# A change to a kernel

A Trainium2 kernel in raw Bass. Each change is traced through the code before it is run; then its result is given, and at the end why.

## The inputs

From the reference program:

~~~python
kernel_name = 'mk_hybrid_d2_jaxref_r8_fc8d51'
~~~

The reference program's inputs, by name, type and shape:

~~~text
L0_attn_a_x: float32 [1, 2048, 128]
L0_attn_a_W_DQ: float32 [128, 32]
L0_attn_a_W_UQ: float32 [32, 128]
L0_attn_a_W_QR: float32 [32, 64]
L0_attn_a_W_DKV: float32 [128, 32]
L0_attn_a_W_UK: float32 [32, 128]
L0_attn_a_W_UV: float32 [32, 128]
L0_attn_a_W_KR: float32 [128, 4]
L0_attn_a_W_O: float32 [128, 128]
L0_attn_b_W_write: float32 [128, 128]
L0_attn_b_W_read: float32 [128, 128]
L0_attn_b_decay: float32 []
L0_attn_b_log_alpha: float32 []
L0_ffn_index_b: int32 [256]
L0_ffn_index_t: int32 [256]
L0_ffn_sw1: float32 [64, 128]
L0_ffn_sb1: float32 [64]
L0_ffn_sw2: float32 [64, 128]
L0_ffn_sb2: float32 [64]
L0_ffn_sw3: float32 [128, 64]
L0_ffn_sb3: float32 [128]
L0_ffn_s_ln_g: float32 [64]
L0_ffn_s_ln_b: float32 [64]
L0_ffn_sg_w: float32 [1, 128]
L0_ffn_sg_b: float32 [1]
L0_ffn_eg_w: float32 [8, 128]
L0_ffn_eg_b: float32 [8]
L0_ffn_exp_bias: float32 [8]
L0_ffn_ew1: float32 [8, 64, 128]
L0_ffn_eb1: float32 [8, 64]
L0_ffn_ew2: float32 [8, 64, 128]
L0_ffn_eb2: float32 [8, 64]
L0_ffn_ew3: float32 [8, 128, 64]
L0_ffn_eb3: float32 [8, 128]
L0_ffn_sel_ln_g: float32 [64]
L0_ffn_sel_ln_b: float32 [64]
L1_attn_a_Wq: float32 [1024, 128]
L1_attn_a_Wk: float32 [1024, 128]
L1_attn_a_Wv: float32 [1024, 128]
L1_attn_a_Wo: float32 [128, 1024]
L1_attn_a_bo: float32 [128]
L1_attn_b_W_qkv: float32 [384, 128]
L1_attn_b_W_out: float32 [128, 128]
L1_ffn_gate_w: float32 [8, 128]
L1_ffn_gate_bias: float32 [8]
L1_ffn_w1: float32 [8, 256, 128]
L1_ffn_w2: float32 [8, 128, 256]
L1_ffn_w3: float32 [8, 256, 128]
L1_ffn_sw1: float32 [256, 128]
L1_ffn_sw2: float32 [128, 256]
L1_ffn_sw3: float32 [256, 128]
~~~

## The kernel

This version passes the check below. Parts that the changes do not touch are left out, as marked.

~~~python
import itertools
from contextlib import ExitStack
import numpy as np
import concourse.bass as bass
from concourse import mybir
ACT = mybir.ActivationFunctionType
ALU = mybir.AluOpType
F32 = mybir.dt.float32
BF16 = mybir.dt.bfloat16
I32 = mybir.dt.int32
F32R = mybir.dt.float32r
AX = mybir.AxisListType
P = 128
S = 2048
T = S // P
G = 4
NB = 512
SPLIT = 4
XO = 4
EPS = 1e-5
STAGES = 8
NH, DH, DR, DL = 16, 8, 4, 32
DQK = DH + DR
# ... lines 24 to 26 left out
NE, FH, M = 8, 64, 256
CD = 64
NX, GI = 9, 256
PARTS = [(0, 0), (0, 1), (1, 0)]
ROWS = [0, 12, 24]
ROWN = 36
# ... lines 33 to 35 left out
        self.tensor, self.words, self.native, self.at = tensor, words, native, 0
    def reset(self):
        self.at = 0
    def take(self, *shape, dtype=None):
        n = int(np.prod(shape))
        words = n if dtype is not BF16 else n // 2
        view = self.tensor[:, self.at:self.at + words]
        self.at += words
        assert self.at <= self.words, (self.at, self.words)
        if dtype not in (None, self.native):
            view = view.bitcast(dtype)
        if len(shape) > 1:
            names = "abcde"[:len(shape)]
            view = view.rearrange(f"p ({' '.join(names)}) -> p {' '.join(names)}",
                                  **{c: n for c, n in zip(names, shape)})
        return view
def program(nc, I, out):
    ctx = ExitStack()
    with ctx:
        def sb(name, shape, dt=F32):
            return ctx.enter_context(nc.sbuf_tensor(name, shape, dt))
        def sem(name):
            return ctx.enter_context(nc.semaphore(name))
        pair = [ctx.enter_context(nc.psum_tensor(f"pair{i}", [P, 2, NB], F32)) for i in range(4)]
        bank = [pair[i // 2][:, i % 2, :] for i in range(8)]
        x = sb("x", [P, T, P])
        xn = sb("xn", [P, T, P])
        xnT = sb("xnT", [P, XO + S])
        ident = sb("ident", [P, P])
# ... lines 65 to 72 left out
        ROUND = 4 * S + 2 * WEIGHTS
        ARENA = 46500 - ROUND
        LATER_AT = 18804
        arena = Arena(sb("arena", [P, ARENA]), ARENA)
        rounded = Arena(sb("rounded", [P, ROUND], F32R), ROUND, F32R)
        xr = rounded.take(2, S)
# ... lines 79 to 95 left out
        def xtile(t):
            return slice(XO + P * t, XO + P * (t + 1))
# ... lines 98 to 132 left out
        def ln_low_group(pool, k, g):
            if k == 7 and g < G - 1:
                pool.wait_ge(g_whi, 3 + g + 1)
            else:
                pool.wait_ge(ln_xnT, 4 * k + g + 1)
            pool.tensor_tensor(xr[:, 1, NB * g:NB * (g + 1)], xnT[:, xcol(g)],
                               xr[:, 0, NB * g:NB * (g + 1)].bitcast(F32), ALU.subtract).then_inc(ln_lo, 1)
# ... lines 140 to 159 left out
        def ln_group_scalar(act, k, g, home=None, high=True):
# ... lines 161 to 164 left out
            act.activation(xnT[:, xcol(g)], home[:, :], ACT.Copy).then_inc(ln_xnT, 1)
# ... lines 166 to 171 left out
        arena.at = T * NH * 32
# ... lines 173 to 187 left out
        arena.at = fold_words
# ... lines 189 to 193 left out
        arena.at = mla_words
# ... lines 195 to 198 left out
        arena.at = mla_words
# ... lines 200 to 275 left out
        def mla_load(sp):
            sp.wait_ge(m_zeroed, 2)
            for half in range(2):
                cols = slice(S // 2 * half, S // 2 * (half + 1))
                for rows in (slice(0, 32), slice(64, 96)):
                    sp.dma_start(cosT[rows, cols], I["cosT"][rows, cols]).then_inc(a_cos[half], 16)
                    sp.dma_start(sinT[rows, cols], I["sinT"][rows, cols]).then_inc(a_cos[half], 16)
            sp.dma_start(m_wo, I["WO"]).then_inc(a_wo2, 16)
        def mla_sync(sp):
# ... lines 285 to 292 left out
            def back(g):
# ... lines 294 to 297 left out
                for side in range(2):
                    for c in range(3):
                        for i in range(2):
                            rows = 48 * (g % 2) + DQK * i
# ... lines 302 to 313 left out
        def rope_add(pool, rows, half, b):
            cols = slice(NB * b, NB * (b + 1))
            pool.tensor_tensor(z[rows, half, cols], z[rows, half, cols], ropes[rows, b % 2], ALU.add).then_inc(a_z, 1)
        def mla_gpsimd(pool, loop_hook):
# ... lines 318 to 323 left out
            for m, (kind, n, h) in enumerate(RING):
# ... lines 325 to 329 left out
                elif kind == "scores":
# ... lines 331 to 333 left out
                    if masked[n]:
                        pool.wait_ge(a_clip, clip_to[m])
                        pool.affine_select(out=pring[:, r, :, c:c + P], in_=pring[:, r, :, c:c + P],
                                           compare_op=ALU.is_ge, fill=0.0, base=0,
                                           pattern=[[0, 2], [1, P]], channel_multiplier=-1).then_inc(a_mask, 1)
                    if h == 1:
                        loop_hook(n)
        def mla_select_gpsimd(pool):
# ... lines 342 to 345 left out
            pool.affine_select(out=low, in_=low, compare_op=ALU.is_ge, fill=0.0, base=-ROWS[1],
                               pattern=[[-64, 2], [-DQK, 2]], channel_multiplier=1).then_inc(m_zeroed, 1)
            pool.wait_ge(m_zeroed, 4)
            pool.affine_select(out=low, in_=low, compare_op=ALU.is_ge, fill=0.0, base=ROWS[1] + DQK - 1,
                               pattern=[[64, 2], [DQK, 2]], channel_multiplier=-1).then_inc(m_zeroed, 1)
# ... lines 351 to 360 left out
        def mla_fold_scalar(act):
# ... lines 362 to 365 left out
            act.activation(m_wv, bank[2][:, 0:P], ACT.Copy).then_inc(a_folded, 1)
        def mla_scalar(act):
            def value_copy(g):
                act.wait_ge(a_v, g + 1)
                act.activation(vpad[:, 4 * g:4 * g + 4, :, 0:DH],
                               bank[6 + g % 2][:, :].rearrange("p (t h d) -> p t h d", t=4, h=NH),
                               ACT.Copy).then_inc(a_vcopied, 1)
# ... lines 373 to 376 left out
            for m, (kind, n, h) in enumerate(RING):
# ... lines 378 to 383 left out
                if kind == "turned":
                    act.activation(attnT, home[m][:, 0, :], ACT.Copy).then_inc(a_exp, 1)
                elif kind == "xnT":
                    act.activation(xnT[:, xcol(h)], home[m][:, 0, :], ACT.Copy).then_inc(a_exp, 1)
                elif kind == "scores":
# ... lines 389 to 393 left out
                    act.activation(pring[:, r % 6, :, c:NB], home[m][:, :, c:NB], ACT.Exp,
                                   scale=float(1.0 / np.sqrt(np.float32(DQK)))).then_inc(a_exp, 1)
# ... lines 396 to 400 left out
                else:
# ... lines 402 to 404 left out
                    act.activation(parts[0:CP, c % 2, :, 0, :], home[m][0:CP, :, :], ACT.Copy).then_inc(a_exp, 1)
# ... lines 406 to 408 left out
            act.activation(oT[:, 0], bank[7][:, :], ACT.Copy).then_inc(a_atc, 1)
            ffn_centred_scalar(act, 1)
        def mla_vector(dve):
# ... lines 412 to 430 left out
            for b in range(G):
# ... lines 432 to 434 left out
                rope(b, pair[b % 3]).then_inc(a_rope, 1)
# ... lines 436 to 441 left out
            def norm_block(j):
# ... lines 443 to 445 left out
                dve.reciprocal(rdenA[:, :].rearrange("p (i h) -> p i h", i=4), o[:, :, :, DH]).then_inc(a_rden, 1)
# ... lines 447 to 453 left out
            for m, (kind, n, h) in enumerate(RING):
# ... lines 455 to 482 left out
                elif kind == "compact":
                    c = compacts.index((kind, n, h))
                    dve.tensor_tensor(parts[0:CP, c % 2, :, 1, :], home[m][0:CP, :, :],
                                      parts[0:CP, c % 2, :, 0, :].bitcast(F32), ALU.subtract).then_inc(a_clip, 1)
# ... lines 487 to 504 left out
        def mla_fold_tensor(pe):
            pe.wait_ge(a_w, 64)
            pe.matmul(bank[0][:, 0:2 * HR], m_dqT[0:DL, :], m_qr2[0:DL, :]).then_inc(a_fold, 1)
            pe.transpose(bank[1][:, 0:DL], m_dkvT[0:DL, :], ident[0:DL, 0:DL]).then_inc(a_fold, 1)
            pe.matmul(bank[2][:, 0:P], m_dkvT[0:DL, :], m_uv[0:DL, :]).then_inc(a_fold, 1)
        def mla_tensor(pe):
# ... lines 511 to 545 left out
            def twist(m):
                _, _, b = RING[m]
                free(m)
                pe.matmul(home[m][0:64, 0, :], m_wab[:, 2, 0:64], xnT[:, xcol(b)]).then_inc(a_scores, 1)
            def prepare(m):
# ... lines 551 to 556 left out
                for side in range(2):
                    rows = slice(64 * side, 64 * side + 64)
# ... lines 559 to 583 left out
            def scores(n):
# ... lines 585 to 590 left out
                for h in range(2):
                    m = place[("scores", n, h)]
                    free(m)
                    for i in range(2):
                        rows = slice(64 * i, 64 * i + ROWN)
# ... lines 596 to 598 left out
            def values(n):
# ... lines 600 to 607 left out
                for head in range(4):
                    r = 2 * n + head // 2
                    ins = pe.matmul(bank[6 + j % 2][32 * head:32 * head + DH + 1, c:NB], vpad[:, kt, 4 * g + head, :],
                                    pring[:, r % 6, head % 2, c:NB], start=(kt == 0), stop=(n == last_unit[(g, qb)]),
                                    tile_position=(0, 32 * head))
# ... lines 613 to 683 left out
        arena.at = resid_words
        f_i1, f_i2 = arena.take(2, M + 2), arena.take(M + 2)
        arena.at = resid_words
        f_bt = arena.take(2, NE + 1, FH, dtype=BF16)
        arena.at = resid_words
# ... lines 689 to 835 left out
        def ffn_centred_scalar(act, part):
# ... lines 837 to 840 left out
            else:
                act.wait_ge(f_fold, 3)
                act.activation(f_w3[0:FH, 4, :], bank[5][0:FH, 0:P], ACT.Copy).then_inc(f_fold, 1)
# ... lines 844 to 859 left out
        def ffn_scalar(act, rep):
            act.wait_ge(f_gath, rep + 1)
            act.activation(f_xm, bank[4][:, 0:M], ACT.Copy).then_inc(f_xmc, 1)
# ... lines 863 to 880 left out
            for m in range(2):
# ... lines 882 to 887 left out
                act.activation(f_moe[:, m, :], bank[5 + 2 * m][:, P:2 * P], ACT.Copy).then_inc(f_moc, 1)
# ... lines 889 to 891 left out
        def ffn_vector(dve, rep):
# ... lines 893 to 937 left out
            dve.tensor_tensor(sc[:, LOG], bank[5][:, 0:2 * (NE + 1)].rearrange("p (m e) -> p m e", m=2),
                              f_bg.unsqueeze(1).broadcast_to([P, 2, NE + 1]), ALU.add).then_inc(f_lg, 1)
# ... lines 940 to 992 left out
        def ffn_gather(pe, rep, g):
# ... lines 994 to 999 left out
            if rep == 0 and g == 1:
                pe.wait_ge(f_fold, 2)
                pe.matmul(bank[5][0:FH, 0:P], f_mid[0:FH, 0:FH], f_w3[0:FH, 4, :])
                for kt in range(5):
                    rows = P if kt < 4 else FH
# ... lines 1005 to 1011 left out
        def ffn_tensor(pe, rep):
# ... lines 1013 to 1051 left out
            def turn_chosen(m):
# ... lines 1053 to 1055 left out
                pe.transpose(bank[5 + 2 * m][0:FH + NE + 1, 0:P], f_z[:, m, 4 * P:], ident[:, :]).then_inc(f_zturn, 1)
            def chosen_out(m):
                pe.wait_ge(f_zc, 2 * rep + m + 1)
                for kt in range(5):
                    rows = P if kt < 4 else FH + NE + 1
# ... lines 1061 to 1089 left out
        arena.at = later_words
# ... lines 1091 to 1096 left out
        arena.at = keep_words
# ... lines 1098 to 1127 left out
        def dla_gpsimd(pool):
# ... lines 1129 to 1132 left out
            pool.iota(b_expoi[:, 2 * P + 1:2 * P + 2], [[1, 1]], base=P, channel_multiplier=0).then_inc(b_iota, 1)
            pool.wait_ge(b_iota, 3)
            pool.affine_select(out=b_pow[:, 0:P], in_=b_pow[:, 0:P], compare_op=ALU.is_ge, fill=0.0, base=-1,
                               pattern=[[1, P]], channel_multiplier=-1).then_inc(b_iota, 1)
            for g in range(G):
                pool.wait_ge(ln_xnT, 8 + g + 1)
                pool.tensor_tensor(b_xdec[:, 4 * g:4 * g + 4, :], xnT[:, xcol(g)].rearrange("p (t n) -> p t n", t=4),
                                   b_pow[:, P:2 * P].unsqueeze(1).broadcast_to([P, 4, P]), ALU.mult).then_inc(b_xd, 1)
# ... lines 1141 to 1168 left out
        def dla_vector(dve):
# ... lines 1170 to 1181 left out
            for g in range(G):
                dve.wait_ge(b_scm, g + 1)
                dve.tensor_tensor(b_sm2[:, 4 * g:4 * g + 4, :], bank[g][:, :].rearrange("p (t n) -> p t n", t=4),
                                  b_pow[:, 0:P].unsqueeze(1).broadcast_to([P, 4, P]), ALU.mult).then_inc(b_smd, 1)
# ... lines 1186 to 1198 left out
        def dla_tensor(pe):
# ... lines 1200 to 1202 left out
            for g in range(G):
                pe.wait_ge(ln_xnT, 8 + g + 1)
                for i in range(4):
                    ins = pe.matmul(bank[g][:, P * i:P * (i + 1)], xnT[:, xtile(4 * g + i)], b_wv)
# ... lines 1207 to 1209 left out
                for i in range(4):
                    ins = pe.transpose(bank[4 + g % 2][:, P * i:P * (i + 1)], xnT[:, shifted(4 * g + i)], ident[:, :])
                ins.then_inc(b_wt, 1)
            for g in range(G):
                pe.wait_ge(b_vc, g + 1)
                for i in range(4):
                    t = 4 * g + i
                    ins = pe.matmul(bank[g][:, P * i:P * (i + 1)], xnT[:, shifted(t)], xnT[:, xtile(t)])
# ... lines 1218 to 1235 left out
        arena.at = LATER_AT
# ... lines 1237 to 1241 left out
        c_wvT = arena.take(NH, CD)
        c_woT = arena.take(NH // 2, P)
        c_bo = arena.take(P)
        c_wnat_words = arena.at
        c_wnat = arena.take(2, NH // 2, P)
        rounded.at = 4 * S
        g_w = [rounded.take(NX * GI) for _ in range(3)]
# ... lines 1249 to 1255 stand in the diff
            sp.dma_start(c_wqkT, I["C_wqkT"]).then_inc(qk_load, 16)
            sp.dma_start(d_w, I["D_w"]).then_inc(later_load, 16)
            sp.dma_start(g_gw, I["G_gw"]).then_inc(later_load, 16)
            sp.dma_start(g_gb, I["G_gb"].partition_broadcast(P)).then_inc(later_load, 16)
            sp.dma_start(g_pref, I["F_pref"].partition_broadcast(P)).then_inc(later_load, 16)
            sp.wait_ge(x_ready, 16)
            sp.dma_start(c_wnat, I["C_wnat"]).then_inc(later_load, 16)
            sp.dma_start(c_bo, I["C_bo"].partition_broadcast(P)).then_inc(later_load, 16)
# ... lines 1264 to 1273 stand in the diff
        c_sq = arena.take(2, NH * CD)
        arena.at -= 2 * NH * CD
        c_z = arena.take(NH, P)
        c_n2 = arena.take(T, 2 * NH)
        c_mx = arena.take(2 * NH)
        c_r = arena.take(4)
# ... lines 1280 to 1298 stand in the diff
        c_kv = arena.take(NH, CD)
        c_vhT = arena.take(NH // 2, P)
        assert arena.at >= ffn_words
        c_wqkT = arena.take(2, NH * CD)
# ... lines 1303 to 1308 stand in the diff
        c_wr = []
# ... lines 1310 to 1315 stand in the diff
        c_consts = sem("c_consts")
        c_qk = sem("c_qk")
        c_sqd = sem("c_sqd")
# ... lines 1319 to 1324 stand in the diff
        c_apc = sem("c_apc")
        c_whi = sem("c_whi")
        c_wlo = sem("c_wlo")
# ... lines 1328 to 1333 left out
        c_vhd = sem("c_vhd")
        c_kvm = sem("c_kvm")
        c_kvd = sem("c_kvd")
# ... lines 1337 to 1373 stand in the diff
                xg = x[:, 4 * g:4 * g + 4, :]
                ins = pool.tensor_tensor(xg, xg, c_bo.unsqueeze(1).broadcast_to([P, 4, P]), ALU.add)
# ... lines 1376 to 1387 stand in the diff
                for i in range(4):
                    hs = slice(4 * i, 4 * i + 4)
                    pool.wait_ge(c_apc, 4 * t + i + 1)
                    if t:
                        pool.wait_ge(c_dm, t)
                    pool.tensor_tensor(c_z[:, hs, :], c_a[:, hs, :],
                                       c_cum[:, P * t:P * (t + 1)].unsqueeze(1).broadcast_to([P, 4, P]), ALU.mult
                                       ).then_inc(c_zd, 1)
                if t and t % 4 == 0:
# ... lines 1397 to 1402 stand in the diff
                act.activation(c_wr[side][:, 0], c_wqkT[:, side], ACT.Copy).then_inc(c_whi, 1)
        def cla_scalar(act):
            ln_group_scalar(act, 4, 0)
            ln_group_scalar(act, 4, 1)
            for n in range(2 * T):
                if n in (2, 4):
                    ln_group_scalar(act, 4, n // 2 + 1)
                act.wait_ge(c_qk, n + 1)
                if n >= 2:
# ... lines 1412 to 1422 stand in the diff
                        act.wait_ge(c_num, 4 * t)
                        act.wait_ge(c_zd, 4 * t)
# ... lines 1425 to 1434 stand in the diff
                act.activation(c_v[:, t % 2].rearrange("p (a h) d -> p a (h d)", a=2), pair[2][:, :, :],
# ... lines 1436 to 1448 stand in the diff
                dve.tensor_tensor(c_wr[side][:, 1], c_wqkT[:, side], c_wr[side][:, 0].bitcast(F32), ALU.subtract
                                  ).then_inc(c_wlo, 1)
        def cla_vector(dve):
            c = lambda ins: link(dve, dve_done, "dve_done", ins)
            for n in range(2 * T):
                dve.wait_ge(c_sqd, n + 1)
                side, t = divmod(n, T)
                dve.tensor_reduce(c_n2[:, t, NH * side:NH * (side + 1)],
                                  c_sq[:, n % 2, :].rearrange("p (h d) -> p h d", d=CD), AX.X, ALU.add
                                  ).then_inc(c_n2d, 1)
            dve.wait_ge(c_n2d, 2 * T)
            dve.tensor_reduce(c_mx, c_n2.rearrange("p t h -> p h t"), AX.X, ALU.max).then_inc(c_norm, 1)
            dve.wait_ge(c_consts, 2)
            dve.tensor_copy(c_cnt, c_cnti)
            dve.wait_ge(c_norm, 2)
            dve.tensor_reduce(c_r[0:2 * NH, 0:1], bank[4][0:2 * NH, 0:P], AX.X, ALU.max).then_inc(c_norm, 1)
            dve.wait_ge(c_norm, 4)
            dve.tensor_scalar(c_diag[0:2 * NH, :], ident[0:2 * NH, 0:2 * NH], c_r[0:2 * NH, 1:2], None, ALU.mult
                              ).then_inc(c_norm, 1)
            dve.wait_ge(c_norm, 6)
            c(dve.tensor_copy(c_rr, bank[4][:, 128:128 + 2 * NH]))
            c(dve.tensor_tensor(c_ch, c_rr[:, 0:NH], c_rr[:, NH:2 * NH], ALU.mult))
            for n, i in enumerate(A_ORDER):
# ... lines 1472 to 1474 left out
                dve.tensor_tensor(hs, bank[i].rearrange("p (h n) -> p h n", h=4),
                                  ch.unsqueeze(2).broadcast_to([P, 4, P]), ALU.mult).then_inc(c_asd, 1)
            dve.wait_ge(ln_xnT, 20)
            def running_sum(g):
                if g:
                    dve.wait_ge(c_cumd, g)
                dve.tensor_tensor_scan(c_cum[:, NB * g:NB * (g + 1)], xnT[:, xcol(g)], c_zero[:, 0:NB],
                                       c_cum[:, NB * g - 1:NB * g] if g else 0.0, ALU.add, ALU.add).then_inc(c_cumd, 1)
# ... lines 1483 to 1492 stand in the diff
                    dve.wait_ge(c_consts, 3)
                dve.wait_ge(c_out, t + 1)
                ins = dve.tensor_tensor(x[:, t, :], bank[7][:, 0:P], x[:, t, :], ALU.add)
                ins.then_inc(x_ready if t % 4 == 3 else c_xadd, 1)
            for t in range(T):
                for i in range(4):
                    hs = slice(4 * i, 4 * i + 4)
# ... lines 1500 to 1502 left out
                    dve.tensor_tensor(c_ar[:, 1, hs, :], bank[i].rearrange("p (h n) -> p h n", h=4),
                                      c_ar[:, 0, hs, :].bitcast(F32), ALU.subtract).then_inc(c_alo, 1)
                if t:
                    outputs(t - 1)
                for i in range(4):
                    hs = slice(4 * i, 4 * i + 4)
                    dve.wait_ge(c_scm, 4 * t + i + 1)
                    dve.scalar_tensor_tensor(c_s[:, hs, :], bank[i].rearrange("p (h n) -> p h n", h=4), 1.0,
                                             c_mask.unsqueeze(1).broadcast_to([P, 4, P]), ALU.add, ALU.mult
# ... lines 1512 to 1514 left out
                else:
                    for g in range(1, G):
                        running_sum(g)
# ... lines 1518 to 1524 stand in the diff
                        ln_moment(dve, 5, g)
                    elif phase == 1:
                        ln_normalise(dve, 5, g)
                    elif phase == 3:
                        gate_steps(dve, 0, g, (0,), bank[5])
                if t in (8, 12):
# ... lines 1531 to 1539 stand in the diff
                        dve.wait_ge(c_kvm, 4 * t + i + 1)
                        own = bank[i][:, 0:4 * CD].rearrange("p (h d) -> p h d", h=4)
                        if t:
# ... lines 1543 to 1550 stand in the diff
            moe_low(dve, 0, 0)
            update(T - 1)
            ln_moment(dve, 5, G - 1)
# ... lines 1554 to 1558 left out
        def cla_tensor(pe):
# ... lines 1560 to 1562 left out
            for n in range(2 * T):
# ... lines 1564 to 1572 left out
                for a in range(2):
                    for q, (v, w) in enumerate(PARTS):
                        ins = pe.matmul(pair[(n + 2) % 3][:, a, :], xr[:, v, P * t:P * (t + 1)],
                                        c_wr[side][:, w, NB * a:NB * (a + 1)], start=(q == 0), stop=(q == 2))
                ins.then_inc(c_qk, 1)
            pe.wait_ge(c_sqd, 2 * T - 2)
            pe.wait_ge(later_load, LATER)
            for n, i in enumerate(A_ORDER):
                if n == 2:
                    pe.wait_ge(c_sqd, 2 * T)
                rows = slice(CD * (i // 2), CD * (i // 2 + 1))
                for j in range(4):
                    ins = pe.matmul(bank[i][:, P * j:P * (j + 1)], c_wnat[rows, 0, 4 * (i % 2) + j, :],
                                    c_wnat[rows, 1, 4 * (i % 2) + j, :])
                ins.then_inc(c_am, 1)
                if n == 2:
                    pe.wait_ge(c_norm, 1)
                    pe.transpose(bank[4][0:2 * NH, 0:P], c_mx, ident[:, :]).then_inc(c_norm, 1)
            pe.wait_ge(c_norm, 5)
            pe.matmul(bank[4][:, 128:128 + 2 * NH], c_ones[0:2 * NH, :], c_diag[0:2 * NH, :]).then_inc(c_norm, 1)
            ends = c_cum.rearrange("p (t n) -> p t n", n=P)[:, 0:T - 1, P - 1]
            def ends_of_chunks():
                pe.wait_ge(c_cumd, G)
                for j in range(NH // 2):
                    ins = pe.matmul(bank[5][:, T * j + 1:T * (j + 1)], c_wvT[:, 2 * j:2 * j + 2, :], ends)
                ins.then_inc(c_norm, 1)
            def project(t):
                for i in range(4):
                    if t == 0:
                        pe.wait_ge(c_asd, (3, 4, 4, 4)[i])
                    elif t < T:
                        pe.wait_ge(c_kvd, 4 * (t - 1) + i + 1)
# ... lines 1605 to 1624 stand in the diff
                    ins = pe.matmul(bank[7][:, 0:P], c_vhT[:, j, :], c_woT[:, j, :], start=(j == 0), stop=(j == NH // 2 - 1))
# ... lines 1626 to 1643 stand in the diff
                pe.wait_ge(c_vc, t + 1)
                if t >= 6 and t % 4 == 2:
                    ln_group_tensor(pe, 5, (t - 6) // 4, bank[5])
# ... lines 1647 to 1650 left out
                for j in range(NH // 2):
# ... lines 1652 to 1656 left out
                    if t:
                        for i in range(2):
                            pe.matmul(o[CD * i:CD * (i + 1), :], c_kv[:, 2 * j + i, :], c_a[:, 2 * j + i, :],
                                      start=True, stop=False, tile_position=(0, CD * i))
                    if j % 2 == 0:
                        pe.wait_ge(c_scd, 4 * t + j // 2 + 1)
                    for i in range(2):
                        ins = pe.matmul(o[CD * i:CD * (i + 1), :], c_v[:, t % 2, 2 * j + i, :], c_s[:, 2 * j + i, :],
# ... lines 1665 to 1685 stand in the diff
        g_wb0 = arena.take(NE, NB)
        g_s = arena.take(3, NB)
        g_yT = arena.take(2, NB)
        assert arena.at <= 8576
        arena.at = 8576
# ... lines 1691 to 1693 left out
        arena.at = c_wnat_words
# ... lines 1695 to 1699 left out
        rounded.at = XR_WORDS
        g_hh = rounded.take(4, 2, NB)
# ... lines 1702 to 1719 left out
        STEPS = [(b, e) for b in range(G) for e in range(NX)]
        HALVES = [(b, e, i) for b, e in STEPS for i in range(2)]
        NHALF = len(HALVES)
        ends = {b: max(m for m, h in enumerate(HALVES) if h[0] == b) for b in range(G)}
        begins = {b: min(m for m, h in enumerate(HALVES) if h[0] == b) for b in range(G)}
# ... lines 1725 to 1729 left out
        def gate_logits(pe, rep, part, home):
            pe.wait_ge(ln_xnT, 20 + 8 * rep + part + 1)
            for i in range(4):
                ins = pe.matmul(home[:, NE * i:NE * (i + 1)], xnT[:, xtile(4 * part + i)], g_gw)
            ins.then_inc(g_gate, 1)
        def gate_turn(pe, rep, part, home):
            pe.wait_ge(g_wtd, 4 * rep + part + 1)
            pe.transpose(home[0:4 * NE, 0:P], g_wt[:, part].rearrange("p e t -> p (e t)"), ident[:, :]).then_inc(g_wtt, 1)
        def gate_exponent(act, rep, part):
            ts = slice(4 * part, 4 * part + 4)
            act.wait_ge(g_gd, 4 * rep + part + 1)
            act.activation(g_lg[:, 2, ts], g_lg[:, 1, ts], ACT.Exp).then_inc(g_ge, 1)
        def gate_turned(act, rep, part, home):
            act.wait_ge(g_wtt, 4 * rep + part + 1)
            act.activation(g_wT[0:4 * NE, part, :], home[0:4 * NE, 0:P], ACT.Copy).then_inc(g_wTd, 1)
        def gate_steps(dve, rep, part, steps, home=None):
            c = lambda ins: link(dve, dve_done, "dve_done", ins)
            ts = slice(4 * part, 4 * part + 4)
# ... lines 1748 to 1757 left out
            if 0 in steps:
# ... lines 1759 to 1761 left out
                dve.tensor_tensor(L[:, 1], lg, over(red[:, 0]), ALU.subtract).then_inc(g_gd, 1)
            if 1 in steps:
                dve.wait_ge(g_ge, 4 * rep + part + 1)
                c(dve.tensor_reduce(red[:, 1], L[:, 2], AX.X, ALU.add))
                c(dve.reciprocal(red[:, 2], red[:, 1]))
# ... lines 1767 to 1777 left out
        def moe_up(pe, rep, m):
# ... lines 1779 to 1783 left out
            for a in range(2):
# ... lines 1785 to 1788 left out
                for q, (w, v) in enumerate(PARTS):
                    source = (g_w, g_wlo)[w][a]
                    ins = pe.matmul(bank[mm % 2] if a == 0 else bank[2 + mm % 4],
                                    source[:, GI * e + P * i:GI * e + P * (i + 1)],
                                    xr[:, v, NB * b:NB * (b + 1)], start=(q == 0), stop=(q == 2))
# ... lines 1794 to 1800 left out
        def moe_high(act, rep, m):
# ... lines 1802 to 1805 left out
            act.activation(g_hh[:, mm % 4, 0, :], bank[2 + mm % 4], ACT.Copy).then_inc(g_hi, 1)
# ... lines 1807 to 1815 left out
        def moe_low(dve, rep, m):
            mm = NHALF * rep + m
            dve.wait_ge(g_hi, mm + 1)
            dve.tensor_tensor(g_hh[:, mm % 4, 1, :], bank[2 + mm % 4], g_hh[:, mm % 4, 0, :].bitcast(F32),
                              ALU.subtract).then_inc(g_lo, 1)
        def moe_sync(sp, rep):
# ... lines 1822 to 1824 left out
            def get(b):
                sp.wait_ge(g_wst, 16 * (4 * rep + b + 1))
                if b >= 2:
                    sp.wait_ge(g_sw, NWEIGHTED * rep + weighted[ends[b - 2]])
                elif rep == 0 and b == 0:
# ... lines 1830 to 1835 stand in the diff
                    if 4 * rep + b:
                        sp.wait_ge(g_wbl[q], 16 * (4 * rep + b))
                    src = g_wd[rep, b, 8 * q:8 * (q + 1), :].rearrange("r n -> (r n)")
# ... lines 1839 to 1843 left out
        def moe_gpsimd(pool, rep):
            for m, (b, e, i) in enumerate(HALVES):
# ... lines 1846 to 1857 left out
        def moe_scalar(act, rep):
            k = 5 + 2 * rep
            def result(b):
# ... lines 1861 to 1863 left out
                act.activation(g_yT[:, b % 2, :], bank[6 + b % 2], ACT.Copy).then_inc(g_yc, 1)
# ... lines 1865 to 1908 left out
        def moe_tensor(pe, rep):
# ... lines 1910 to 1916 left out
            def down(m):
# ... lines 1918 to 1920 left out
                if m == begins[b]:
                    if b == 0:
                        if rep == 1:
# ... lines 1924 to 1929 stand in the diff
                        pe.wait_ge(x_ready, 4 * k + b - 1)
                for q, (w, v) in enumerate(PARTS):
                    source = (g_w, g_wlo)[w][2]
                    ins = pe.matmul(bank[6 + b % 2], source[:, GI * e + P * i:GI * e + P * (i + 1)], g_hh[:, mm % 4, v, :],
                                    start=(m == begins[b] and q == 0), stop=(m == ends[b] and q == 2))
                ins.then_inc(g_dn, 1)
            def turn(b):
                pe.wait_ge(g_yc, 4 * rep + b + 1)
                for i in range(4):
                    ins = pe.transpose(bank[6 + b % 2][:, P * i:P * (i + 1)], g_yT[:, b % 2, P * i:P * (i + 1)], ident[:, :])
# ... lines 1940 to 1962 left out
        rounded.at = XR_WORDS
        d_aT = rounded.take(2, S)
        d_v = arena.take(T, P)
        d_p = arena.take(2, S)
# ... lines 1967 to 1982 left out
        SC7 = float(np.float32(1.0) / np.sqrt(np.float32(P)))
        def soft_scalar(act):
            act.wait_ge(d_fold, 1)
            act.activation(d_a, bank[0][:, 0:P], ACT.Copy)
            act.activation(d_b, bank[0][:, P:2 * P], ACT.Copy).then_inc(d_fold, 1)
            for n in range(8):
                act.wait_ge(d_pre, n + 1)
                dst = d_aT[:, 0, NB * n:NB * (n + 1)] if n < 4 else d_v[:, 4 * (n - 4):4 * (n - 3), :].rearrange("p t n -> p (t n)")
                act.activation(dst, bank[n % 4], ACT.Copy).then_inc(d_prec, 1)
            def turned(t):
                for i in range(2):
# ... lines 1994 to 1997 left out
                    act.activation(d_pT[:, i, :], bank[4 + i], ACT.Copy).then_inc(d_trA, 1)
# ... lines 1999 to 2014 left out
            def keep_high(g):
                act.activation(xr[:, 0, NB * g:NB * (g + 1)], xnT[:, xcol(g)], ACT.Copy).then_inc(g_whi, 1)
# ... lines 2017 to 2021 left out
        def soft_vector(dve):
# ... lines 2023 to 2043 left out
            for n in range(4):
                dve.wait_ge(d_prec, n + 1)
                dve.tensor_tensor(d_aT[:, 1, NB * n:NB * (n + 1)], bank[n],
                                  d_aT[:, 0, NB * n:NB * (n + 1)].bitcast(F32), ALU.subtract).then_inc(d_low, 1)
            for t in range(T):
                for a in range(2):
                    dve.wait_ge(d_s, 2 * t + a + 1)
                    dve.tensor_reduce(d_m[:, t, a:a + 1], pair[a][:, :, :], AX.XY, ALU.max).then_inc(d_max, 1)
# ... lines 2052 to 2177 left out
        def _(pool):
            pool.memset(cosT, 1.0).then_inc(m_zeroed, 1)
            pool.memset(ident[:, :], 0.0).then_inc(ident_done, 1)
            pool.memset(mhalf[:, :], -0.5).then_inc(ident_done, 1)
            pool.wait_ge(ident_done, 2)
            pool.affine_select(out=ident[:, :], in_=ident[:, :], compare_op=ALU.not_equal, fill=1.0, base=0,
                               pattern=[[-1, P]], channel_multiplier=1).then_inc(ident_done, 1)
# ... lines 2185 to 2289 left out
def host_layout(inputs):
# ... lines 2291 to 2339 left out
    for kt in range(4):
        for half in range(2):
            rows = slice(FH * half, FH * (half + 1))
# ... lines 2343 to 2351 left out
    for name, rows in (("F_ib", f("L0_ffn_index_b")), ("F_it", f("L0_ffn_index_t"))):
# ... lines 2353 to 2383 left out
~~~

## The check

Each version is built for the chip and then run in the instruction-level simulator with its race detector on. The run must end, and the outputs must be finite and agree with the reference within bounds. A version can fail by a data race, a semaphore race, a deadlock, NaN or inf, wrong values, a read of memory that it has not written, or a refusal by the build. The simulator fills memory that was never written with NaN and refuses most reads of bytes that still belong to an earlier tile.

## Change 1, to the kernel above

~~~diff
--- before.py
+++ after.py
@@ -1249,7 +1249,7 @@
         g_wlo = [rounded.take(NX * GI) for _ in range(3)]
         later_load = sem("later_load")
         qk_load = sem("qk_load")
-        g_stage = [sem(f"g_stage{i}") for i in range(2)]
+        g_stage = [sem(f"g_stage{i}") for i in range(3)]
         g_split = sem("g_split")
         def later_weights(sp):
             sp.wait_ge(x_ready, 4)
@@ -1264,10 +1264,8 @@
             sp.dma_start(c_wvT, I["C_wvT"]).then_inc(later_load, 16)
             sp.dma_start(c_woT, I["C_woT"]).then_inc(later_load, 16)
             for j in range(3):
-                if j == 2:
-                    sp.wait_ge(g_split, 1)
                 source = I["G_w13"][:, j].rearrange("p e h -> p (e h)") if j < 2 else I["G_w2"].rearrange("p e a n -> p (e a n)")
-                sp.dma_start(g_raw[:, j % 2, :], source).then_inc(g_stage[j % 2], 16)
+                sp.dma_start(raw_of(j), source).then_inc(g_stage[j], 16)
         LATER = 128
         arena.reset()
         c_as = arena.take(NH, P)
@@ -1280,19 +1278,14 @@
         c_diag = arena.take(2 * NH)
         c_rr = arena.take(2 * NH)
         c_ch = arena.take(NH)
-        c_ones = arena.take(P)
         c_mask = arena.take(P)
-        c_cnt = arena.take(P)
+        arena.at += 2 * P
         c_cnti = arena.take(P, dtype=I32)
         c_cum = arena.take(S)
         c_zero = arena.take(NB)
         arena.at -= NB
-        c_rep = arena.take(NH // 2, P)
-        c_den = arena.take(2, P)
-        arena.at += S - (NH // 2 + 2) * P
-        c_unit = arena.take(4, 32)
-        c_sel = arena.take(NH // 2, P)
-        c_vs = arena.take(NH // 2, T)
+        c_rep = arena.take(2, NB)
+        g_raw2 = arena.take(NX * GI)
         raw_words = arena.at
         c_v = arena.take(2, NH, CD)
         c_a = arena.take(NH, P)
@@ -1303,6 +1296,10 @@
         arena.at -= 2 * NH * CD
         c_s = arena.take(NH, P)
         work_words = arena.at
+        arena.at = c_wnat_words + (13 * T + G) * NE + 8 * T + 4 * G * NE + G * P
+        c_vs = arena.take(NH // 2, T)
+        c_ones = arena.take(P)
+        c_cnt = arena.take(P)
         arena.at = raw_words
         g_raw = arena.take(2, NX * GI)
         arena.at = work_words
@@ -1310,6 +1307,8 @@
         for words in (4 * S + 2 * NX * GI, 4 * S + 5 * NX * GI):
             rounded.at = words
             c_wr.append(rounded.take(2, NH * CD))
+        rounded.at = 4 * S + 2 * NX * GI
+        c_wvr = rounded.take(2, NH * CD)
         rounded.at = XR_WORDS
         c_ar = rounded.take(2, NH, P)
         assert arena.at <= LATER_AT, arena.at
@@ -1319,6 +1318,8 @@
         c_n2d = sem("c_n2d")
         c_norm = sem("c_norm")
         c_cumd = sem("c_cumd")
+        c_wvd = sem("c_wvd")
+        c_rcd = sem("c_rcd")
         c_am = sem("c_am")
         c_asd = sem("c_asd")
         c_apm = sem("c_apm")
@@ -1337,37 +1338,26 @@
         c_zd = sem("c_zd")
         c_dm = sem("c_dm")
         c_rdd = sem("c_rdd")
-        c_rpm = sem("c_rpm")
-        c_rpc = sem("c_rpc")
         c_out = sem("c_out")
         c_xadd = sem("c_xadd")
         g_whi = sem("g_whi")
+        raw_of = lambda j: g_raw[:, j] if j < 2 else g_raw2
         def split_high(act, j):
-            act.wait_ge(g_stage[j % 2], 16 * (j // 2 + 1))
-            act.activation(g_w[j], g_raw[:, j % 2, :], ACT.Copy).then_inc(g_whi, 1)
-        def split_low(pool, j, c=slice(0, NX * GI)):
+            act.wait_ge(g_stage[j], 16)
+            act.activation(g_w[j], raw_of(j), ACT.Copy).then_inc(g_whi, 1)
+        def split_low(pool, j):
             pool.wait_ge(g_whi, j + 1)
-            ins = pool.tensor_tensor(g_wlo[j][:, c], g_raw[:, j % 2, c], g_w[j][:, c].bitcast(F32), ALU.subtract)
-            if c.stop == NX * GI:
-                ins.then_inc(g_split, 1)
+            pool.tensor_tensor(g_wlo[j], raw_of(j), g_w[j].bitcast(F32), ALU.subtract).then_inc(g_split, 1)
         A_ORDER = (2, 3, 0, 1)
         def cla_gpsimd(pool):
             pool.wait_ge(x_ready, 16)
             pool.memset(c_ones, 1.0)
             pool.memset(c_zero, 0.0)
             pool.memset(c_mask, 1.0)
-            pool.memset(c_unit, 0.0)
-            for j in range(NH // 2):
-                row = 32 * (j // 2) + 2 * (j % 2)
-                pool.tensor_copy(c_sel[:, j].rearrange("p (h n) -> p h n", h=2),
-                                 ident[:, row:row + 2].unsqueeze(2).broadcast_to([P, 2, CD]))
             pool.iota(c_cnti, [[1, P]], base=1, channel_multiplier=0).then_inc(c_consts, 1)
             pool.wait_ge(c_consts, 1)
             pool.affine_select(out=c_mask, in_=c_mask, compare_op=ALU.is_ge, fill=0.0, base=0,
-                               pattern=[[1, P]], channel_multiplier=-1)
-            for j in range(4):
-                ins = pool.memset(c_unit[:, j, j:j + 1], 1.0)
-            ins.then_inc(c_consts, 1)
+                               pattern=[[1, P]], channel_multiplier=-1).then_inc(c_consts, 1)
             pool.wait_ge(later_load, LATER)
             pool.wait_ge(ln_xn, 20)
             for g in range(G):
@@ -1376,12 +1366,11 @@
             ins.then_inc(c_consts, 1)
             for j in range(2):
                 split_low(pool, j)
-            pool.wait_ge(c_qk, 2 * T)
-            split_low(pool, 2, slice(0, 1536))
+            pool.wait_ge(c_wvd, 1)
+            pool.tensor_tensor(c_wvr[:, 1], c_wvT.rearrange("p h d -> p (h d)"), c_wvr[:, 0].bitcast(F32), ALU.subtract
+                               ).then_inc(c_wvd, 1)
             pool.wait_ge(c_norm, 3)
             pool.tensor_tensor(c_r[0:2 * NH, 1:2], c_r[0:2 * NH, 0:1], mhalf[0:2 * NH, 0:1], ALU.pow).then_inc(c_norm, 1)
-            pool.wait_ge(c_asd, 1)
-            split_low(pool, 2, slice(1536, NX * GI))
             for t in range(T):
                 if t % 4 == 0:
                     pool.wait_ge(c_cumd, t // 4 + 1)
@@ -1397,6 +1386,7 @@
                     ln_rstd_group(pool, 5, t // 4 - 1)
                 if t >= 6 and t % 4 == 2:
                     ln_low_group(pool, 5, (t - 6) // 4)
+            split_low(pool, 2)
         def cla_high(act):
             act.wait_ge(qk_load, 16)
             for side in range(2):
@@ -1412,11 +1402,14 @@
                     act.wait_ge(c_n2d, n - 1)
                 act.activation(c_sq[:, n % 2, :].rearrange("p (a n) -> p a n", a=2), pair[(n + 2) % 3][:, :, :],
                                ACT.Square).then_inc(c_sqd, 1)
-                if n in (12, 18, 26):
-                    split_high(act, (12, 18, 26).index(n))
+                if n == 22:
+                    act.wait_ge(later_load, LATER)
+                    act.activation(c_wvr[:, 0], c_wvT.rearrange("p h d -> p (h d)"), ACT.Copy).then_inc(c_wvd, 1)
+                if n in (12, 18):
+                    split_high(act, (12, 18).index(n))
             for t in range(T):
                 if t == 0:
-                    act.wait_ge(g_split, 3)
+                    act.wait_ge(g_split, 2)
                 for i in range(4):
                     act.wait_ge(c_apm, 4 * t + i + 1)
                     if t:
@@ -1425,10 +1418,6 @@
                     src = bank[i].rearrange("p (h n) -> p h n", h=4)
                     act.activation(c_a[:, 4 * i:4 * i + 4, :], src, ACT.Copy)
                     act.activation(c_ar[:, 0, 4 * i:4 * i + 4, :], src, ACT.Copy).then_inc(c_apc, 1)
-                if t:
-                    act.wait_ge(c_rpm, t)
-                    act.activation(c_rep.rearrange("p (a j) n -> p a (j n)", a=2), pair[2][:, :, :], ACT.Copy
-                                   ).then_inc(c_rpc, 1)
                 act.wait_ge(c_vm, t + 1)
                 if t >= 2:
                     act.wait_ge(c_kvm, 4 * (t - 1))
@@ -1436,13 +1425,13 @@
                                ACT.Copy).then_inc(c_vc, 1)
                 if t >= 6 and t % 4 == 2:
                     ln_group_scalar(act, 5, (t - 6) // 4, bank[5])
+                if t == T - 1:
+                    split_high(act, 2)
                 if t in (7, 11, 15):
                     gate_exponent(act, 0, (t - 7) // 4)
                 if t == 12:
                     gate_turned(act, 0, 0, bank[5])
             moe_silu(act, 0, 0)
-            act.wait_ge(c_rpm, T)
-            act.activation(c_rep.rearrange("p (a j) n -> p a (j n)", a=2), pair[2][:, :, :], ACT.Copy).then_inc(c_rpc, 1)
         def cla_low(dve):
             for side in range(2):
                 dve.wait_ge(c_whi, side + 1)
@@ -1483,10 +1472,11 @@
             running_sum(0)
             def outputs(t):
                 dve.wait_ge(c_num, 4 * t + 4)
-                dve.wait_ge(c_rpc, t + 1)
+                dve.wait_ge(c_rcd, t + 1)
                 for j in range(NH // 2):
                     ins = dve.scalar_tensor_tensor(c_vhT[:, j, :], bank[6 + j // 4][:, P * (j % 4):P * (j % 4 + 1)],
-                                                   c_vs[:, j, t:t + 1], c_rep[:, j, :], ALU.add, ALU.mult)
+                                                   c_vs[:, j, t:t + 1], c_rep[:, j // 4, P * (j % 4):P * (j % 4 + 1)],
+                                                   ALU.add, ALU.mult)
                 ins.then_inc(c_vhd, 1)
             def update(t):
                 if t == 0:
@@ -1518,7 +1508,8 @@
                     dve.memset(c_vs[:, :, 0:1], 0.0)
                     dve.wait_ge(c_norm, 7)
                     dve.tensor_copy(c_vs[:, :, 1:T],
-                                    bank[5][:, 0:T * NH // 2].rearrange("p (j t) -> p j t", t=T)[:, :, 1:T])
+                                    bank[5][:, 0:T * NH // 2].rearrange("p (j t) -> p j t", t=T)[:, :, 1:T]
+                                    ).then_inc(c_norm, 1)
                 if t >= 4:
                     g, phase = t // 4 - 1, t % 4
                     if phase == 0:
@@ -1531,9 +1522,6 @@
                     gate_steps(dve, 0, t // 4 - 2, (1, 2))
                 if t in (9, 13):
                     gate_steps(dve, 0, t // 4 - 2, (3, 4))
-                dve.wait_ge(c_dm, t + 1)
-                c(dve.scalar_tensor_tensor(c_den[:, 0], bank[4][:, 0:P], float(P * t), c_cnt, ALU.add, ALU.add))
-                dve.reciprocal(c_den[:, 1], c_den[:, 0]).then_inc(c_rdd, 1)
                 if t < T - 1:
                     for i in range(4):
                         hs = slice(4 * i, 4 * i + 4)
@@ -1543,8 +1531,16 @@
                             dve.wait_ge(c_kvd, 4 * t)
                             dve.tensor_tensor(c_kv[:, hs, :], own, c_kv[:, hs, :], ALU.add).then_inc(c_kvd, 1)
                         else:
-                            dve.wait_ge(g_split, 3)
+                            dve.wait_ge(g_split, 2)
                             dve.tensor_copy(c_kv[:, hs, :], own).then_inc(c_kvd, 1)
+                dve.wait_ge(c_dm, t + 1)
+                for a in range(2):
+                    dve.scalar_tensor_tensor(c_rep[:, a].rearrange("p (j n) -> p j n", j=4),
+                                             bank[4 + a].rearrange("p (j n) -> p j n", j=4), float(P * t),
+                                             c_cnt.unsqueeze(1).broadcast_to([P, 4, P]), ALU.add, ALU.add
+                                             ).then_inc(c_rdd, 1)
+                dve.wait_ge(c_rdd, 2 * t + 2)
+                dve.reciprocal(c_rep, c_rep).then_inc(c_rcd, 1)
             outputs(T - 1)
             moe_times(dve, 0, 0)
             moe_times(dve, 0, 1)
@@ -1605,20 +1601,22 @@
                     for j in range(4):
                         ins = pe.matmul(bank[i][:, P * j:P * (j + 1)], c_as[:, 4 * i + j, :], xnT[:, xtile(t)])
                     ins.then_inc(c_apm, 1)
-            def repeat(t):
-                pe.wait_ge(c_rdd, t + 1)
+            def sums(t):
                 if t >= 6 and t % 4 == 2:
                     pe.wait_ge(ln_xnT, 20 + (t - 6) // 4 + 1)
                 if t >= 7 and t % 4 == 3:
                     pe.wait_ge(g_gd, (t - 7) // 4 + 1)
                 if t == 12:
                     pe.wait_ge(g_wTd, 1)
-                for q in range(NH // 4):
-                    for a in range(2):
-                        rows, j = slice(CD * a, CD * (a + 1)), 4 * a + q
-                        ins = pe.matmul(bank[4 + a][:, P * q:P * (q + 1)], c_sel[rows, j], c_den[rows, 1],
-                                        tile_position=(CD * a, 0))
-                ins.then_inc(c_rpm, 1)
+                if t == 0:
+                    pe.wait_ge(c_norm, 8)
+                for j in range(NH // 2):
+                    if j % 2 == 0:
+                        pe.wait_ge(c_zd, 4 * t + j // 2 + 1)
+                    for i in range(2):
+                        ins = pe.matmul(bank[4 + j // 4][CD * i:CD * (i + 1), P * (j % 4):P * (j % 4 + 1)],
+                                        c_ones[:, 0:CD], c_z[:, 2 * j + i, :], tile_position=(0, CD * i))
+                ins.then_inc(c_dm, 1)
             def finish(t):
                 pe.wait_ge(c_vhd, t + 1)
                 for j in range(NH // 2):
@@ -1626,18 +1624,20 @@
                 ins.then_inc(c_out, 1)
             for t in range(T):
                 project(t)
-                if t:
-                    repeat(t - 1)
                 for i in range(4):
                     pe.wait_ge(c_alo, 4 * t + i + 1)
                     for q, (v, w) in enumerate(PARTS):
                         ins = pe.matmul(bank[i], xr[:, v, P * t:P * (t + 1)], c_ar[:, w, 4 * i:4 * i + 4, :],
                                         start=(q == 0), stop=(q == 2))
                     ins.then_inc(c_scm, 1)
-                if t:
-                    pe.wait_ge(c_rpc, t)
+                if t == 0:
+                    pe.wait_ge(c_wvd, 2)
                 for a in range(2):
-                    ins = pe.matmul(pair[2][:, a, :], xnT[:, xtile(t)], c_wvT[:, 8 * a:8 * (a + 1), :])
+                    if t:
+                        pe.wait_ge(c_rdd, 2 * (t - 1) + a + 1)
+                    for q, (v, w) in enumerate(PARTS):
+                        ins = pe.matmul(bank[4 + a], xr[:, v, P * t:P * (t + 1)], c_wvr[:, w, NB * a:NB * (a + 1)],
+                                        start=(q == 0), stop=(q == 2))
                 ins.then_inc(c_vm, 1)
                 if t:
                     finish(t - 1)
@@ -1665,21 +1665,15 @@
                                         start=(t == 0), stop=True, tile_position=(0, CD * i))
                     if j % 2 == 1:
                         ins.then_inc(c_num, 1)
-                pe.wait_ge(c_zd, 4 * t + 4)
-                for j in range(4):
-                    for i in range(4):
-                        ins = pe.matmul(bank[4][32 * i:32 * (i + 1), 0:P], c_unit[:, j, :], c_z[:, 4 * i + j, :],
-                                        start=(j == 0), stop=(j == 3), tile_position=(0, 32 * i))
-                ins.then_inc(c_dm, 1)
                 if t == 0:
                     ends_of_chunks()
+                sums(t)
                 if t < T - 1:
                     for i in range(4):
                         pe.matmul(bank[i][:, 0:4 * CD], xn[:, t, :], c_v[:, t % 2, 4 * i:4 * i + 4, :]).then_inc(c_kvm, 1)
             moe_up(pe, 0, 0)
-            repeat(T - 1)
             moe_up(pe, 0, 1)
-            pe.wait_ge(c_rpc, T)
+            pe.wait_ge(c_rdd, 2 * T)
             moe_up(pe, 0, 2)
             finish(T - 1)
         arena.reset()
@@ -1830,6 +1824,7 @@
                     sp.wait_ge(c_dm, T)
                 elif rep == 0:
                     sp.wait_ge(x_ready, 20)
+                    sp.wait_ge(g_split, 3)
                 else:
                     sp.wait_ge(g_sw, NWEIGHTED)
                 for q in range(4):
@@ -1924,6 +1919,7 @@
                             pe.wait_ge(g_gd, 4 * rep + 3)
                         else:
                             pe.wait_ge(c_vhd, T)
+                            pe.wait_ge(g_split, 3)
                     elif b == 1:
                         pe.wait_ge(g_wTd, 4 * rep + 4)
                     else:
~~~

### Trace

1. Hunks in order.
- `g_stage` grows to 3 semaphores, and the DMA for j=2 goes to `raw_of(2)` without a `g_split` wait.
- Arena: `c_den`, `c_unit` and `c_sel` go. `c_rep` becomes (2, NB), `g_raw2` is new, and `c_vs`, `c_ones`, `c_cnt` move behind `c_wnat_words`.
- Rounded: new `c_wvr` at 4S+2·NX·GI.
- Semaphores: `c_wvd`, `c_rcd` in, `c_rpm`, `c_rpc` out.
- Pool: constants trimmed, `c_wvr[:,1]` added, `split_low(2)` after the loop.
- ACT: `c_wvr[:,0]` at n=22, `g_split` 2, `split_high(2)` at t=15, no `c_rep` copies.
- DVE: `outputs` waits `c_rcd`, c_norm gets an eighth increment, and denominators are read from banks 4 and 5.
- PE: `sums` replaces `repeat` and the unit matmuls, and V uses the rounded parts.
- SP `get(1)` and PE `down` wait `g_split` 3.

2. Arena words. `c_as` 0..2048, `c_z` (over `c_sq`) ..4096, `c_n2` ..4608, then 32+4+32+32+16 gives 4724. Old: ones, mask, cnt, cnti to 5236. New: mask to 4852, a gap of 256 to 5108, cnti to 5236. `c_cum` ends at 7284 and `c_rep` at 8308. Then `g_raw2` (2304) ends at 10612. The old path was 8308+256+768+128+1024+128 = 10612. `raw_words` is the same. Then 2048+2048+1024+1024+2048 = 18804 = `LATER_AT`, so the assertion holds.

3. Does the moved group fit? ROUND = 8192+13824 = 22016 if WEIGHTS is the six g_w arrays' half, so ARENA = 24484. The offset is (208+4)·8+128+128+512 = 2464, plus 384 gives 2848. `c_wnat_words` is 18804 + left-out takes + 2176, which leaves 656 words for `d_w`, `g_gw`, `g_gb`, `g_pref`. Those takes are left out, as are the gate takes behind `c_wnat_words`. A `d_w` of four P-wide matrices with small tables would fit. The sum cannot be closed, but nothing printed contradicts it.

4. Who owns 8308..10612 when the j=2 DMA lands? SP is past `sp.wait_ge(x_ready, 16)`, the point after which the old Pool code wrote `c_unit` and `c_sel` in that range. `c_zero` is 7284..7796, outside. Readers are ACT (`g_stage[2]` ≥ 16) and Pool (`g_whi` ≥ 3). A later owner starts at 8576: its loads come in rep 1, behind `g_sw` NWEIGHTED, and on SP also behind `get(1)` of rep 0, which now waits x_ready 20 and `g_split` 3. Lines 1691-1693 are left out, so any other buffer there is not visible.

5. Does g_raw still protect `c_v`, `c_a`, `c_kv`? g_raw spans 10612..15220. `c_v` starts at 10612, `c_a` at 12660, `c_kv` at 14708. ACT waits `g_split` 2 at t=0 and DVE does so before the first `c_kv` copy. Both splits 0 and 1 are finished then; j=2 no longer lives there. Sufficient.

6. Rounded space. `c_wvr` is on `c_wr[0]` (side 0, n<16). ACT writes it at n=22 after `act.wait_ge(c_qk, 23)`, so side 0 matmuls are done. The source wait is `later_load` 128 = 8 DMAs × 16: d_w, g_gw, g_gb, g_pref, wnat, bo, wvT, woT. Pool writes part 1 after c_wvd ≥ 1, and PE waits c_wvd 2. `g_w[2]` covers the same words: ACT's `split_high(2)` at t=15 follows `c_vm` 16, the last V matmuls. `g_wlo[2]` covers `c_wr[1]`, last read at c_qk 32, which ACT waited for before `g_whi` 3. The removed Pool wait on c_qk is thus covered.

7. The removed `c_asd` 1 wait: Pool's next write is `c_z` over `c_sq`. DVE finished `c_sq` before c_norm 1, and Pool waits c_norm 3. It also waits `c_apc`, which follows `c_asd` through PE and ACT.

8. V values. xr tile t holds layer 4 high and low parts, which the scores read in the same iteration. Layer 5 overwrites group 0 (tiles 0..3) at t=6, group 1 (4..7) at t=10, group 2 (8..11) at t=14, all behind the tile in use. Three F32R products accumulate in one full bank each, `start` on q=0. Columns NB·a match heads 8a..8a+7, as ACT's copy expects.

9. Banks 4 and 5 across t. V(t) waits `c_rdd` 2(t-1)+1 and +2: at t=1, 1 and 2; at t=15, 29 and 30. DVE's two reads increment exactly those. ACT reads pair 2, then PE waits `c_vc` t+1, then optional ln or gate work in bank 5, then `sums(t)`. At t=6 `sums` waits ln_xnT 21, at t=7 g_gd 1, at t=12 g_wTd 1. At t=0 `ends_of_chunks` fills bank 5 and `sums` waits c_norm 8. Increments are DVE, PE, DVE, Pool, DVE, PE, PE, DVE = 8. The PSUM rule of keeping engines apart by bank × quadrant, in the Trainium skill's PSUM page, is met by these waits.

10. Can `sums` and DVE lock each other? DVE at t=7 runs `gate_steps` before `dve.wait_ge(c_dm, t + 1)`. DVE's `c_vs` copy precedes it at t=0. DVE takes `c_kvm` before `c_dm`, while PE issues kvm after sums, and sums needs nothing from DVE after that point. ACT at t=12 reaches `gate_turned` without needing c_dm. `split_high(2)` needs only its DMA. No cycle.

11. Values of `sums`. Output partitions CD·i.., block j hold the column sum of `c_z` head 2j+i, on all 64 rows. Old `c_sel` picked row 32(j//2)+2(j%2)+h, again head 2j+h. Adding P·t and `c_cnt` (1..128, all partitions) gives the same denominator. `outputs` indexes `c_rep[:, j // 4, P * (j % 4) ...]`, matching. Waits `4 * t + j // 2 + 1` cover heads 4(j//2)..+3. No sum accumulates, so a start flag clearing bits beside it loses no data. Each DVE operation has one PSUM input, which is legal.

12. `c_rep` hazards. It overlays `c_zero`; the first write follows c_dm 1, hence c_cumd 4. The in-place reciprocal waits c_rdd 2t+2, and `outputs` waits c_rcd t+1. The Trainium skill's Vector page says a same-engine read-after-write needs a semaphore, and both have one. Pool rewrites `c_z` only after `c_dm` t.

13. Tail. `moe_up` 0 and 1 use banks 0,2 and 1,3; `moe_up` 2 uses bank 4, after `pe.wait_ge(c_rdd, 2 * T)`. `down` reads `g_w[2]` and `g_wlo[2]` after `g_split` 3, which implies `g_whi` 3. `get(0)` overwrites 0..4096 after c_dm 16, and `sums(15)` was the last `c_z` reader. ACT's lost c_rpm wait ordered only `c_rep`; `c_a`, `c_ar`, `c_v` keep c_num, c_zd and c_kvm.

14. Weighing. No certain fault was found. The open points are the left-out takes (space, or a second owner at 8576). The riskiest new access is `g_raw2` read late by Pool, closed by the waits on `g_sw`, which Pool raises only after `split_low(2)`; next is `sums` in bank 5, closed by c_norm 8, ln_xnT, g_gd and g_wTd. The forecast is a pass.

Verdict before the run: it passes the check (chance of passing: 83 in 100).

### Result

The version passed the check. It also gave the right result on a Trainium2 chip.

## Why change 1 passed

A near version failed with a semaphore race:

~~~text
SemaphoreRace: Activation (I-2599) waits for semaphore $189 g_stage0 >= 16, which can be met by SP (I-162) (incremented it to 16) and also by SP (I-164) (incremented it to 32): on hardware the wait may pass after either.
~~~

From that version to this one:

~~~diff
--- before.py
+++ after.py
@@ -1250,5 +1250,5 @@
         later_load = sem("later_load")
         qk_load = sem("qk_load")
-        g_stage = [sem(f"g_stage{i}") for i in range(2)]
+        g_stage = [sem(f"g_stage{i}") for i in range(3)]
         g_split = sem("g_split")
         def later_weights(sp):
@@ -1266,5 +1266,5 @@
             for j in range(3):
                 source = I["G_w13"][:, j].rearrange("p e h -> p (e h)") if j < 2 else I["G_w2"].rearrange("p e a n -> p (e a n)")
-                sp.dma_start(raw_of(j), source).then_inc(g_stage[j % 2], 16)
+                sp.dma_start(raw_of(j), source).then_inc(g_stage[j], 16)
         LATER = 128
         arena.reset()
@@ -1273,6 +1273,4 @@
         arena.at -= 2 * NH * CD
         c_z = arena.take(NH, P)
-        c_vs = arena.take(NH // 2, T)
-        arena.at -= T * NH // 2
         c_n2 = arena.take(T, 2 * NH)
         c_mx = arena.take(2 * NH)
@@ -1281,7 +1279,6 @@
         c_rr = arena.take(2 * NH)
         c_ch = arena.take(NH)
-        c_ones = arena.take(P)
         c_mask = arena.take(P)
-        c_cnt = arena.take(P)
+        arena.at += 2 * P
         c_cnti = arena.take(P, dtype=I32)
         c_cum = arena.take(S)
@@ -1300,4 +1297,8 @@
         c_s = arena.take(NH, P)
         work_words = arena.at
+        arena.at = c_wnat_words + (13 * T + G) * NE + 8 * T + 4 * G * NE + G * P
+        c_vs = arena.take(NH // 2, T)
+        c_ones = arena.take(P)
+        c_cnt = arena.take(P)
         arena.at = raw_words
         g_raw = arena.take(2, NX * GI)
@@ -1343,5 +1344,5 @@
         raw_of = lambda j: g_raw[:, j] if j < 2 else g_raw2
         def split_high(act, j):
-            act.wait_ge(g_stage[j % 2], 16 * (j // 2 + 1))
+            act.wait_ge(g_stage[j], 16)
             act.activation(g_w[j], raw_of(j), ACT.Copy).then_inc(g_whi, 1)
         def split_low(pool, j):
@@ -1824,4 +1825,5 @@
                 elif rep == 0:
                     sp.wait_ge(x_ready, 20)
+                    sp.wait_ge(g_split, 3)
                 else:
                     sp.wait_ge(g_sw, NWEIGHTED)
~~~

The easiest place to break is the staging of the three weight loads. The change drops `sp.wait_ge(g_split, 1)`, so SP issues j=0, 1 and 2 with nothing between them. In the kernel before the change that wait protected the shared semaphore: `g_split` reaches 1 only after Pool's subtraction, which follows `g_whi` 1, which follows Activation's own wait for 16 on `g_stage[0]`. Only then could j=2 raise the same semaphore to 32.

The near version already used `raw_of(j)` but kept `then_inc(g_stage[j % 2], 16)`. The message shows the result: `g_stage0 >= 16` can be met by SP's increment to 16 or by its increment to 32. Here `g_stage` has three members, each DMA raises `g_stage[j]` once, and `act.wait_ge(g_stage[j], 16)` has one possible source.

The deciding rule is in the message and in the Trainium skill's DMA page: two DMAs in flight that share a semaphore can meet a wait before the first has fully landed. On a chip the near version could likely read `g_raw[:, 0]` partly stale; not run.

The landing area is separate too: `g_raw2` holds words 8308 to 10612, and `get(1)` waits `sp.wait_ge(g_split, 3)` before later loads.

The trace in hindsight. The forecast was right. Steps 4 and 13 carry much of it: step 4 names `g_stage[2]` ≥ 16 as the gate for the j=2 load, and step 13 follows `g_split` 3 into `down`. Yet no step asks whether j=0 and j=2 could meet one wait once SP's `g_split` wait was gone, which is the fault the near version had. Step 3 rests on a guessed WEIGHTS and left-out takes ("would fit"); step 4 leaves open a second owner near 8576. The pass settles that the build found space and that the check met no conflict there.

To carry over. When a wait between DMAs is removed so that they can be in flight together, check, for each wait on a semaphore that two of them increment, that every increment the wait does not count is ordered after the wait or after the increments it counts.
